# A change to a kernel

A Trainium2 kernel in raw Bass. Each change is traced through the code before it is run; then its result is given, and at the end why.

## The inputs

From the reference program:

~~~python
kernel_name = 'mk_lm_tower_d1_tok_ids1024_r4_bd6b4f'
~~~

The reference program's inputs, by name, type and shape:

~~~text
x: int32 [64, 128]
L0_tok_tw0: float32 [64, 256]
L0_tok_tw1: float32 [448, 256]
L0_tok_tw2: float32 [3584, 256]
L0_tok_tw3: float32 [46161, 256]
L0_tok_ts0: float32 [1, 256]
L0_tok_ts1: float32 [1, 256]
L0_tok_ts2: float32 [1, 256]
L0_tok_ts3: float32 [1, 256]
L0_attn_norm1_w: float32 [256]
L0_attn_in_proj_w: float32 [1064, 256]
L0_attn_conv_w: float32 [544, 1, 4]
L0_attn_conv_b: float32 [544]
L0_attn_A_param: float32 [8, 16]
L0_attn_dt_bias: float32 [8]
L0_attn_D_skip: float32 [8]
L0_attn_out_proj_w: float32 [256, 512]
L0_attn_out_proj_b: float32 [256]
L0_attn_norm2_w: float32 [256]
L0_attn_fc1_w: float32 [1024, 256]
L0_attn_fc1_b: float32 [1024]
L0_attn_fc2_w: float32 [256, 1024]
L0_attn_fc2_b: float32 [256]
L0_ffn_weight_int8: int8 [256, 256]
L0_ffn_weight_scale: float32 [256, 1]
L0_ffn_bias: float32 [256]
~~~

## The kernel

This version passes the check below. Parts that the changes do not touch are left out, as marked.

~~~python
from contextlib import ExitStack
import concourse.bass as bass
from concourse import mybir
from concourse.alu_op_type import AluOpType as ALU
ACT = mybir.ActivationFunctionType
AX = mybir.AxisListType
F32 = mybir.dt.float32
BF16 = mybir.dt.bfloat16
I32 = mybir.dt.int32
I8 = mybir.dt.int8
P = 128
SEQS, LEN, D = 64, 128, 256
KD = D // P
G = 4
GROUPS = SEQS // G
TOK = G * LEN
DIN, NST, HEADS, HP = 512, 16, 8, 64
# ... lines 18 to 24 stand in the diff
CL = LEN // CH
SC = G * CH
LANES = HG * SC
TIERS = [0, 64, 512, 4096, 50257]
LEVELS = [0.0, 127.0, 31.0, 7.0]
TIER3 = TIERS[4] - TIERS[3]
ROWS3 = TIER3 // P
REST3 = TIER3 - ROWS3 * P
STREAM = 12
FOLD = 6
TILES3 = ROWS3 // STREAM
RING = 6
GATHERS = 8
MAGIC = 12582912.0
RSQRT_SEED = 1597463007.0
DOWN40, DOWN80 = 2.0 ** -40, 2.0 ** -80
COLUMNS = (("a_eff", HG), ("omega", HG), ("neg_omega", HG), ("inv_a", HG), ("norm1", KD), ("norm2", KD),
           ("bc_tap", TAPS), ("bc_bias", 1), ("dt_bias", 1), ("u_tap", UT * TAPS), ("u_bias", UT), ("d_skip", UT),
           ("fc1_bias", FT), ("part0", 1), ("part1", 1), ("neg_part0", 1), ("eps6", 1), ("inv_levels", 4))
WIDTH = sum(n for _, n in COLUMNS)
class Signal:
    def __init__(self, sem, per):
        self.sem, self.per = sem, per
    def at(self, g, k=None):
        return g * self.per + (self.per if k is None else k)
def build(nc, a, out):
    with ExitStack() as ctx:
        def sb(name, shape, dt=F32):
            return ctx.enter_context(nc.sbuf_tensor(name, shape, dt))
        def sem(name):
            return ctx.enter_context(nc.semaphore(name))
# ... lines 56 to 62 stand in the diff
        w_q = sb("w_q", [P, KD, D], BF16)
# ... lines 64 to 70 stand in the diff
        fc2_b = sb("fc2_b", [P, D])
        tok = sb("tok", [P, 3, SEQS])
        off1 = sb("off1", [P, SEQS])
        rs1 = sb("rs1", [P, SEQS])
        mu3 = sb("mu3", [P, SEQS])
        rs3 = sb("rs3", [P, SEQS])
        gmax = sb("gmax", [P, G])
        small = sb("small", [P, 16])
        where = {}
        for name, n in COLUMNS:
            where[name] = (sum(w for _, w in where.values()), n)
        def c(name, i=0, rows=slice(0, P)):
            return cols[rows, where[name][0] + i:where[name][0] + i + 1]
        def cn(name, rows=slice(0, P)):
            s, n = where[name]
            return cols[rows, s:s + n]
        bank = [ctx.enter_context(nc.psum_tensor(f"bank{i}", [P, 512], F32)) for i in range(8)]
        tb, sbk, pj = bank[0:2], bank[2:4], bank[4:8]
        ids_in, const_in, weight_in = sem("ids_in"), sem("const_in"), sem("weight_in")
        rows_in = [sem(f"rows_in{i}") for i in range(RING)]
        gathered = [sem(f"gathered{i}") for i in range(SEQS // GATHERS)]
        tile_read = sem("tile_read")
        max_step = sem("max_step")
        hot_made, hot_T, hot_rows = sem("hot_made"), sem("hot_T"), sem("hot_rows")
        ts_row = sem("ts_row")
        peak_step = sem("peak_step")
        abs_made = sem("abs_made")
        w_late, w_scaled = sem("w_late"), sem("w_scaled")
        ts_used = sem("ts_used")
        ones_made = sem("ones_made")
        a_floored, a_rooted = sem("a_floored"), sem("a_rooted")
# ... lines 102 to 108 left out
        with ExitStack() as part:
            def tmp(name, shape, dt=F32):
                return part.enter_context(nc.sbuf_tensor(name, shape, dt))
# ... lines 112 to 121 left out
            w8 = tmp("w8", [P, KD, D // 4], I32)
# ... lines 123 to 138 left out
            WEIGHTS = ((w_in, "w_in"), (w8, "w_q"), (norm_sum, "norm_sum"), (causal, "causal"))
            QUADS = SEQS // 4
            PAIRS = SEQS // 2
            SETS = 3
            HOT_FROM = 8
            pair_bank = (bank[0], bank[1], bank[4], bank[5], bank[6], bank[7])
            block = part.enter_context(nc.Block())
            @block.sync
            def _(sp):
                sp.dma_start(ids[:], a["ids_t"]).then_inc(ids_in, 16)
                sp.dma_start(ts4[:], a["ts"]).then_inc(const_in, 16)
                sp.dma_start(tsb[:], a["ts_rows"]).then_inc(const_in, 16)
                sp.dma_start(cols[:], a["cols"]).then_inc(const_in, 16)
                sp.dma_start(ident[:], a["ident"]).then_inc(const_in, 16)
                for n, (src, np_, nr, _) in enumerate(tiles):
                    if n >= RING:
                        sp.wait_ge(tile_read, n - RING + 1)
                    sp.dma_start(ring[n % RING][0:np_, 0:nr, :], src).then_inc(rows_in[n % RING], 16)
                for dst, name in LATE:
                    sp.dma_start(dst[:], a[name]).then_inc(w_late, 16)
            @block.gpsimd
            def _(pool):
                pool.memset(ones[:], 1.0).then_inc(ones_made, 1)
# ... lines 162 to 169 left out
            def _(act):
# ... lines 171 to 174 left out
                def magnitude(n):
                    np_, nr = tiles[n][1:3]
                    act.wait_ge(rows_in[n % RING], 16 * (n // RING + 1))
                    act.activation(ring[n % RING][0:np_, 0:nr, :], ring[n % RING][0:np_, 0:nr, :], ACT.Abs) \
# ... lines 179 to 190 left out
            def _(pe):
                pe.wait_ge(const_in, 64)
                pe.wait_ge(hot_made, 5)
                def turn_tiers(q):
                    if q >= 2:
                        pe.wait_ge(hot_rows, q - 1)
                    for r in range(4):
                        last = pe.transpose(bank[2 + q % 2][0:4, r * P:(r + 1) * P], hot[:, 4 * q + r, :], ident[:])
                    last.then_inc(hot_T, 1)
                turn_tiers(0)
                turn_tiers(1)
                for q in range(QUADS):
                    pe.wait_ge(hot_rows, q + 1)
                    for n in (2 * q, 2 * q + 1):
                        if n >= 2 * SETS:
                            pe.wait_ge(ts_used, n - 2 * SETS + 1)
                        for r in range(2):
                            b = 2 * n + r
                            last = pe.matmul(pair_bank[n % (2 * SETS)][:, r * D:(r + 1) * D],
                                             hot4[:, q % 2, (b % 4) * P:(b % 4 + 1) * P], ts4[:],
                                             start=True, stop=True)
                        last.then_inc(ts_row, 1)
# ... lines 213 to 218 left out
                pe.matmul(bank[3][:, 0:4], ones[0:4, :], diag[:], start=True, stop=True).then_inc(maxT, 1)
            @block.vector
            def _(dve):
# ... lines 222 to 230 left out
                dve.tensor_scalar(hot[:, :, 0], ge[:, 1, :], -1.0, 1.0, ALU.mult, ALU.add).then_inc(hot_made, 1)
# ... lines 232 to 240 left out
                dve.tensor_tensor(small[:, 2:4], small[:, 2:4], small[:, 0:2], ALU.add).then_inc(newton, 1)
# ... lines 242 to 256 left out
                def fold_rows(np_, tier, t, r0, nr):
                    acc = peak[0:np_, tier - 1, 0:nr, :]
                    return dve.tensor_tensor(acc, ring[t][0:np_, r0:r0 + nr, :], acc, ALU.max)
                for n, (_, np_, nr, tier) in enumerate(tiles):
# ... lines 261 to 263 left out
                    for r0 in range(0, nr, FOLD):
                        if folds[0]:
                            dve.wait_ge(peak_step, folds[0])
                        last = fold_rows(np_, tier, n % RING, r0, min(FOLD, nr - r0))
                        if r0 + FOLD < nr:
                            last.then_inc(peak_step, 1)
                            folds[0] += 1
                    last.then_inc(tile_read, 1)
# ... lines 272 to 274 left out
                    if n == HOT_FROM + QUADS + 1:
                        dve.wait_ge(weight_in, 16 * len(WEIGHTS))
                        for k in range(KD):
                            dve.tensor_scalar(w_in[:, k, :], w_in[:, k, :], c("norm1", k), None, ALU.mult)
# ... lines 279 to 291 left out
                dve.wait_ge(tier_max, 2)
                dve.tensor_reduce(tmax[:, 1:4], colmax[:], AX.X, ALU.max, apply_absolute_value=True) \
                    .then_inc(max_step, 1)
                dve.wait_ge(maxT, 1)
                dve.tensor_reduce(tmaxr[:, 0:1], bank[2][0:4, 0:P], AX.X, ALU.max).then_inc(max_step, 1)
                dve.wait_ge(max_step, 4)
                dve.tensor_scalar(diag[:], ident[0:4, 0:4], tmaxr[:, 0:1], None, ALU.mult).then_inc(max_step, 1)
                n = 4
                dve.wait_ge(maxT, 2)
                dve.tensor_scalar(small[:, 4:8], bank[3][:, 0:4], 1e-8, None, ALU.max).then_inc(tok_step, 1)
                dve.wait_ge(tok_step, n + 1)
                dve.tensor_tensor(small[:, 8:12], small[:, 4:8], cn("inv_levels"), ALU.mult).then_inc(tok_step, 1)
                dve.wait_ge(tok_step, n + 2)
                dve.reciprocal(small[:, 12:16], small[:, 8:12]).then_inc(tok_step, 1)
                dve.wait_ge(tok_step, n + 3)
                n += 3
                for i in (1, 2, 3):
                    for dst, s in ((0, small[:, 12 + i:13 + i]), (1, small[:, 8 + i:9 + i])):
                        first = hot[:, :, 0] if i == 1 else tok[:, dst, :]
                        last = dve.scalar_tensor_tensor(tok[:, dst, :], hot[:, :, i], s, first, ALU.mult, ALU.add)
                    last.then_inc(tok_step, 1)
                    n += 1
                    dve.wait_ge(tok_step, n)
        LEAD = 3
        stage = ctx.enter_context(ExitStack())
        def sb(name, shape, dt=F32):
            return stage.enter_context(nc.sbuf_tensor(name, shape, dt))
        xr = sb("xr", [P, G, D])
        xT = sb("xT", [P, KD, TOK])
        mT = sb("mT", [P, KD, TOK])
        xl = sb("xl", [P, G, D])
# ... lines 323 to 332 stand in the diff
        rm = sb("rm", [P, CL, LANES])
        d_rep = sb("d_rep", [P, HG, TOK])
        b_rep = sb("b_rep", [P, TOK])
        c_rep = sb("c_rep", [P, TOK])
        bk = sb("bk", [P, CL, LANES])
        ends = sb("ends", [P, 4, SC])
        rm_end = sb("rm_end", [P, SC])
        Kf = sb("Kf", [P, HG * G, 2 * P])
        Qf = sb("Qf", [P, HG, TOK])
        qbd = [sb(f"qbd{i}", [P, CH, 4, CL]) for i in range(2)]
        MT = [sb(f"MT{i}", [P, CH, 4, CL]) for i in range(2)]
        uT = sb("uT", [P, UT, TOK])
        utok = sb("utok", [P, G, DIN])
        sq = utok[:].rearrange("p j f -> p (j f)")
        sz = sb("sz", [P, UT, TOK])
        gl = [sb(f"gl{i}", [P, TOK]) for i in range(LEAD)]
        ssq = sb("ssq", [P, 6, G])
        half = sb("half", [P, G])
        eps5 = sb("eps5", [P, G])
        eps6 = sb("eps6", [P, G])
# ... lines 353 to 359 stand in the diff
        ln = signal("ln", 9)
        xr_ready = signal("xr_ready", G)
        xr_T = signal("xr_T", KD)
        xT_ready = signal("xT_ready", KD)
        small_mm = signal("small_mm", 1)
        tap0 = signal("tap0", 1)
        dt_in = signal("dt_in", 2)
        cv = signal("cv", TAPS - 1)
        bc_silu = signal("bc_silu", 1)
        bc_sq = signal("bc_sq", 1)
        dt_act = signal("dt_act", 2)
        ss_mm = signal("ss_mm", 1)
        nrm_act = signal("nrm_act", 3)
        nrm_dve = signal("nrm_dve", 3)
        d_ready = signal("d_ready", 1)
        bc_ready = signal("bc_ready", 1)
        d_stored = signal("d_stored", 16)
        bc_stored = signal("bc_stored", 16)
        d_in = signal("d_in", 16 * 4 * HG)
        b_in = signal("b_in", 16 * 2 * 4)
        c_in = signal("c_in", 16 * 2 * 4)
        x_ready = signal("x_ready", 4)
        bk_ready = signal("bk_ready", HG)
        rec = signal("rec", 2 * CL)
        sq_ready = signal("sq_ready", 1)
        kq = signal("kq", 11)
        inverted = signal("inverted", 1)
        k_ready = signal("k_ready", 3)
        q_ready = signal("q_ready", HG)
        u_mm = signal("u_mm", UT)
        u_tap0 = signal("u_tap0", UT)
        u_cv = signal("u_cv", UT * (TAPS - 1))
# ... lines 392 to 408 left out
        xm_T = signal("xm_T", KD)
        xmT_ready = signal("xmT_ready", KD)
# ... lines 411 to 425 left out
        def dve_quantise(dve, g):
            tk = lambda i, j: tok[:, i, bass.ds(g * G + j, 1)]
            for j in range(G):
                dve.tensor_scalar(rows(g, j), rows(g, j), tk(0, j), tk(2, j), ALU.mult, ALU.add).then_inc(quant.sem, 1)
# ... lines 430 to 440 left out
        def pool_norm_factors(pool, g):
# ... lines 442 to 445 left out
            pool.tensor_tensor(lnst[:, 0, :], var, eps5[:], ALU.add).then_inc(ln.sem, 1)
# ... lines 447 to 453 left out
            pool.tensor_tensor(lnst[:, 3, :], lnst[:, 3, :], eps6[:], ALU.add).then_inc(ln.sem, 1)
# ... lines 455 to 458 left out
            pool.tensor_copy(rs1[:, bass.ds(g * G, G)], lnst[:, 1, :]).then_inc(ln.sem, 1)
            pool.tensor_tensor(off1[:, bass.ds(g * G, G)], mv[:, :, 0], lnst[:, 1, :], ALU.mult).then_inc(ln.sem, 1)
        def dve_rms_rows(dve, g):
            if since(g):
                dve.wait_ge(xr_T.sem, xr_T.at(g - 1))
            if since(g, 3):
                dve.wait_ge(xm_T.sem, xm_T.at(g - 3))
            dve.wait_ge(ln.sem, ln.at(g))
            for j in range(G):
                dve.tensor_scalar(xr[:, j, :], rows(g, j), mv[:, j, 0:1], lnst[:, 6, j:j + 1],
                                  ALU.subtract, ALU.mult).then_inc(xr_ready.sem, 1)
        def pe_transpose_rows(pe, g):
            pe.wait_ge(xr_ready.sem, xr_ready.at(g))
            if since(g, 2):
                pe.wait_ge(utok_ready.sem, utok_ready.at(g - 2))
            elif since(g):
                pe.wait_ge(nrm_act.sem, nrm_act.at(0, 1))
                pe.wait_ge(d_ready.sem, d_ready.at(0))
            for k in range(KD):
                for j in range(G):
                    last = pe.transpose(tb[k][:, j * LEN:(j + 1) * LEN], xr[:, j, k * P:(k + 1) * P], ident[:])
                last.then_inc(xr_T.sem, 1)
        def act_rows_T(act, g):
            if since(g):
                act.wait_ge(z_mm.sem, z_mm.at(g - 1))
            for k in range(KD):
                act.wait_ge(xr_T.sem, xr_T.at(g, k + 1))
                act.activation(xT[:, k, :], tb[k][:, :], ACT.Copy).then_inc(xT_ready.sem, 1)
        def project(pe, dst, c0, c1, done):
            for k in range(KD):
                last = pe.matmul(dst, w_in[:, k, c0:c1], xT[:, k, :], start=(k == 0), stop=(k == KD - 1))
# ... lines 490 to 577 stand in the diff
                    act.wait_ge(rec.sem, rec.at(g - 1))
                    act.wait_ge(bk_ready.sem, bk_ready.at(g - 1))
                act.wait_ge(d_in.sem, d_in.at(g))
            for hg in hgs:
                for part, w in ((0, "omega"), (1, "neg_omega")):
                    act.activation(X2[:, :, part, hg * SC:(hg + 1) * SC], chunks(d_rep[:, hg, :]), ACT.Copy,
                                   scale=c(w, hg)).then_inc(x_ready.sem, 1)
        def dve_bk(dve, g, hg):
            if hg == 0:
                if since(g):
                    dve.wait_ge(k_ready.sem, k_ready.at(g - 1))
                dve.wait_ge(x_ready.sem, x_ready.at(g))
                dve.wait_ge(b_in.sem, b_in.at(g))
            s = slice(hg * SC, (hg + 1) * SC)
            dve.scalar_tensor_tensor(bk[:, :, s], X2[:, :, 0, s], c("inv_a", hg), chunks(b_rep[:]),
                                     ALU.mult, ALU.mult).then_inc(bk_ready.sem, 1)
        def pool_recurrence(pool, g, steps):
            if steps[0] == 0:
                if since(g):
                    pool.wait_ge(kq.sem, kq.at(g - 1))
                    pool.wait_ge(k_ready.sem, k_ready.at(g - 1))
                pool.wait_ge(x_ready.sem, x_ready.at(g))
            for t in steps:
                if t:
                    pool.wait_ge(rec.sem, rec.at(g, 2 * t))
                pool.tensor_tensor(stp[:], Gs[:, t, ::-1, :], X2[:, t, :, :], ALU.mult).then_inc(rec.sem, 1)
                pool.wait_ge(rec.sem, rec.at(g, 2 * t + 1))
                pool.tensor_tensor(Gs[:, t + 1, :, :], Gs[:, t, :, :], stp[:], ALU.add).then_inc(rec.sem, 1)
        def act_squares(act, g):
            act.wait_ge(rec.sem, rec.at(g))
            if since(g):
                act.wait_ge(y_mm.sem, y_mm.at(g - 1))
            act.activation(sq.rearrange("p (t a l) -> p t a l", t=CL, a=2), Gs[:, 1:, :, :], ACT.Square, scale=DOWN40) \
# ... lines 611 to 615 left out
        def dve_keys(dve, g):
            dve.wait_ge(sq_ready.sem, sq_ready.at(g))
            sq4 = sq.rearrange("p (t a l) -> p t a l", t=CL, a=2)
            dve.tensor_tensor(rm[:], sq4[:, :, 0, :], sq4[:, :, 1, :], ALU.add).then_inc(kq.sem, 1)
# ... lines 620 to 635 left out
            for hg in range(HG):
                dve.tensor_tensor(Qf[:, hg, :].rearrange("p (s t) -> p s t", t=CL),
                                  Gs[:, 1:, 0, hg * SC:(hg + 1) * SC].rearrange("p t s -> p s t"),
# ... lines 639 to 643 left out
            dve.scalar_tensor_tensor(ends[:, 2, :], ends[:, 0, :], c("part1"), ends[:, 2, :], ALU.mult, ALU.add)
            dve.scalar_tensor_tensor(ends[:, 3, :], ends[:, 0, :], c("neg_part0"), ends[:, 3, :],
                                     ALU.mult, ALU.add).then_inc(kq.sem, 1)
            dve.wait_ge(kq.sem, kq.at(g, 8))
            t1 = sq[:, 0:2 * SC * CL].rearrange("p (a s t) -> p a s t", a=2, s=SC)
            bcast = lambda i: ends[:, i, :].unsqueeze(2).to_broadcast([P, SC, CL])
# ... lines 650 to 652 left out
            dve.tensor_tensor(t1[:, 0], t1[:, 0], t1[:, 1], ALU.add).then_inc(kq.sem, 1)
# ... lines 654 to 657 left out
        def dve_queries(dve, g):
            dve.wait_ge(inverted.sem, inverted.at(g))
            for hg in range(HG):
                q = Qf[:, hg, :].rearrange("p (s t) -> p s t", t=CL)
                dve.scalar_tensor_tensor(q, rm[:, :, hg * SC:(hg + 1) * SC].rearrange("p t s -> p s t"), DOWN80, q,
                                         ALU.mult, ALU.mult).then_inc(q_ready.sem, 1)
        def pe_u(pe, g):
            for f in range(UT):
                if since(g):
                    pe.wait_ge(gate1.sem, gate1.at(g - 1, f + 1))
                project(pe, pj[f][:, :], DIN + f * P, DIN + (f + 1) * P, u_mm.sem)
        def act_u_tap0(act, g):
            for f in range(UT):
# ... lines 671 to 673 left out
                act.activation(uT[:, f, :], pj[f][:, :], ACT.Identity, bias=c("u_bias", f),
                               scale=c("u_tap", f * TAPS + TAPS - 1)).then_inc(u_tap0.sem, 1)
        def dve_conv_u(dve, g, tiles):
            n = tiles[0] * (TAPS - 1)
            for i in range(1, TAPS):
                for f in tiles:
                    ps = pj[f][:, :].rearrange("p (s t) -> p s t", s=G)
                    acc = uT[:, f, :].rearrange("p (s t) -> p s t", s=G)
# ... lines 682 to 685 left out
                    dve.scalar_tensor_tensor(acc[:, :, i:], ps[:, :, 0:LEN - i],
                                             c("u_tap", f * TAPS + TAPS - 1 - i), acc[:, :, i:],
                                             ALU.mult, ALU.add).then_inc(u_cv.sem, 1)
                    n += 1
        def u_convolved(f):
            return (TAPS - 2) * 2 + f + 1 if f < 2 else (f + 1) * (TAPS - 1)
        def act_silu_u(act, g, tiles):
            for f in tiles:
                act.wait_ge(u_cv.sem, u_cv.at(g, u_convolved(f)))
                act.activation(uT[:, f, :], uT[:, f, :], ACT.Silu).then_inc(u_ready.sem, 1)
        def pe_z(pe, g, f):
            pe.wait_ge(u_cv.sem, u_cv.at(g, u_convolved(f)))
            project(pe, pj[f][:, :], f * P, (f + 1) * P, z_mm.sem)
        def act_silu_z(act, g, tiles):
            if tiles[0] == 0 and since(g):
                act.wait_ge(o_mm.sem, o_mm.at(g - 1))
            for f in tiles:
                act.wait_ge(z_mm.sem, z_mm.at(g, f + 1))
                act.activation(sz[:, f, :], pj[f][:, :], ACT.Silu).then_inc(z_ready.sem, 1)
        def pe_u_T(pe, g, staged, j):
            if j == 0:
                pe.wait_ge(u_ready.sem, u_ready.at(g))
                if staged is not None:
                    pe.wait_ge(nrm_act.sem, nrm_act.at(staged, 1))
# ... lines 710 to 712 left out
            for f in range(UT):
                last = pe.transpose(tb[j % 2][:, f * P:(f + 1) * P], uT[:, f, j * LEN:(j + 1) * LEN], ident[:])
            last.then_inc(u_T.sem, 1)
        def act_utok(act, g):
# ... lines 717 to 719 left out
            for j in range(G):
                act.wait_ge(u_T.sem, u_T.at(g, j + 1))
                act.activation(utok[:, j, :], tb[j % 2][:, :], ACT.Copy).then_inc(utok_ready.sem, 1)
        def dve_layer_norm(dve, g):
# ... lines 724 to 727 left out
            for j in range(G):
                dve.scalar_tensor_tensor(xl[:, j, :], rows(g, j), rs1[:, bass.ds(g * G + j, 1)], out_b[:],
                                         ALU.mult, ALU.add).then_inc(xl_ready.sem, 1)
        def act_q_blocks(act, g, which):
# ... lines 732 to 735 left out
            for i in which:
                hg, j = divmod(i, G)
                if i >= 2:
                    act.wait_ge(s_mm.sem, s_mm.at(g, i - 1))
                for hh in range(4):
                    own = slice(32 * hh, 32 * hh + 32)
                    act.activation(qbd[i % 2][own, :, hh, :],
                                   Qf[own, hg, j * LEN:(j + 1) * LEN].rearrange("p (c t) -> p c t", c=CH), ACT.Copy) \
                        .then_inc(qbd_ready.sem, 1)
        def pe_scores(pe, g, i):
            hg, j = divmod(i, G)
# ... lines 747 to 752 left out
            for ch in range(CH):
                last = pe.matmul(sbk[i % 2][:, ch * 4 * CL:(ch + 1) * 4 * CL], Kf[:, hg * G + j, ch * P:(ch + 1) * P],
                                 qbd[i % 2][:, ch, :, :], start=True, stop=True)
            last.then_inc(s_mm.sem, 1)
        def dve_mask(dve, g, i):
# ... lines 758 to 762 left out
            dve.tensor_tensor(MT[i % 2][:], sbk[i % 2][:, :].rearrange("p (c h t) -> p c h t", c=CH, h=4),
                              causal[:].unsqueeze(2).to_broadcast([P, CH, 4, CL]), ALU.mult).then_inc(m_ready.sem, 1)
        def pe_scan_out(pe, g, i):
            hg, j = divmod(i, G)
# ... lines 767 to 772 left out
            for hh in range(4):
                head = 4 * hg + hh
                last = pe.matmul(pj[head // 2][64 * (head % 2):64 * (head % 2) + 64, j * LEN:(j + 1) * LEN],
                                 utok[:, j, head * HP:(head + 1) * HP], MT[i % 2][:, :, hh, :], start=True, stop=True)
            last.then_inc(y_mm.sem, 1)
        def dve_gate(dve, g):
            for f in range(UT):
                dve.wait_ge(y_mm.sem, y_mm.at(g, G * (f // 2 + 1)))
                dve.scalar_tensor_tensor(uT[:, f, :], uT[:, f, :], c("d_skip", f), pj[f][:, :], ALU.mult, ALU.add) \
# ... lines 782 to 786 left out
        def pe_out(pe, g):
            pe.wait_ge(m_ready.sem, m_ready.at(g))
            for n in range(2):
                for j in (2 * n, 2 * n + 1):
                    for f in range(UT):
                        if j == 0:
                            pe.wait_ge(yg_ready.sem, yg_ready.at(g, f + 1))
                        last = pe.matmul(sbk[n][:, (j % 2) * D:(j % 2 + 1) * D], sz[:, f, j * LEN:(j + 1) * LEN],
                                         w_out[:, f, :], start=(f == 0), stop=(f == UT - 1))
                last.then_inc(o_mm.sem, 1)
        def dve_x2(dve, g, n):
            dve.wait_ge(xl_ready.sem, xl_ready.at(g))
            dve.wait_ge(o_mm.sem, o_mm.at(g, n + 1))
            for j in (2 * n, 2 * n + 1):
                dve.scalar_tensor_tensor(xl[:, j, :], sbk[n][:, (j % 2) * D:(j % 2 + 1) * D],
                                         off1[:, bass.ds(g * G + j, 1)], xl[:, j, :], ALU.subtract, ALU.add) \
                    .then_inc(x2_ready.sem, 1)
        def act_sum_squares(act, g, n):
            if n == 0 and since(g):
                act.wait_ge(f2_mm.sem, f2_mm.at(g - 1))
            for j in (2 * n, 2 * n + 1):
                act.wait_ge(x2_ready.sem, x2_ready.at(g, j + 1))
                act.activation(gl[n][:, (j % 2) * D:(j % 2 + 1) * D], xl[:, j, :], ACT.Square,
                               accum_out=ssq[:, 0, j:j + 1]).then_inc(ssq_ready.sem, 1)
        def dve_rms(dve, g):
            dve.wait_ge(ssq_ready.sem, ssq_ready.at(g))
            dve.tensor_scalar(ssq[:, 1, :], ssq[:, 0, :], 1.0 / D, 1e-6, ALU.mult, ALU.add).then_inc(rsq.sem, 1)
# ... lines 814 to 817 left out
            dve.tensor_scalar(ssq[:, 2, :].bitcast(I32), ssq[:, 3, :].bitcast(I32), -1.0, RSQRT_SEED,
                              ALU.mult, ALU.add).then_inc(rsq.sem, 1)
            n = 3
            for _ in range(3):
# ... lines 822 to 827 left out
                dve.scalar_tensor_tensor(ssq[:, 2, :], ssq[:, 4, :], 1.5, ssq[:, 2, :], ALU.add, ALU.mult) \
                    .then_inc(rsq.sem, 1)
                n += 3
        def act_rms_rows(act, g, staged):
# ... lines 832 to 835 left out
            for j in range(G):
                act.activation(xr[:, j, :], xl[:, j, :], ACT.Copy, scale=ssq[:, 2, j:j + 1]).then_inc(xm_ready.sem, 1)
        def pe_mlp_T(pe, g):
            pe.wait_ge(xm_ready.sem, xm_ready.at(g))
            for k in range(KD):
                for j in range(G):
                    last = pe.transpose(sbk[k][:, j * LEN:(j + 1) * LEN], xr[:, j, k * P:(k + 1) * P], ident[:])
                last.then_inc(xm_T.sem, 1)
        def act_mlp_T(act, g):
            for k in range(KD):
                act.wait_ge(xm_T.sem, xm_T.at(g, k + 1))
                act.activation(mT[:, k, :], sbk[k][:, :], ACT.Copy).then_inc(xmT_ready.sem, 1)
        def pe_fc1(pe, g, n, scanned):
# ... lines 849 to 855 left out
            for k in range(KD):
                last = pe.matmul(pj[n % 4][:, :], w_fc1[:, k, n * P:(n + 1) * P], mT[:, k, :],
                                 start=(k == 0), stop=(k == KD - 1))
            last.then_inc(f1_mm.sem, 1)
        def act_gelu(act, g, n):
# ... lines 861 to 865 left out
            act.activation(gl[n % LEAD][:], pj[n % 4][:, :], ACT.Gelu_apprx_tanh, bias=c("fc1_bias", n)) \
                .then_inc(gelu.sem, 1)
        def pe_fc2(pe, g, n):
# ... lines 869 to 871 left out
            for j in range(G):
                last = pe.matmul(sbk[j // 2][:, (j % 2) * D:(j % 2 + 1) * D], gl[n % LEAD][:, j * LEN:(j + 1) * LEN],
                                 w_fc2[:, n, :], start=(n == 0 and j % 2 == 0), stop=(n == FT - 1),
                                 skip_group_check=True)
                if n == FT - 1 and j == 1:
                    last.then_inc(f2_mm.sem, 1)
            last.then_inc(f2_mm.sem, 1)
        def pool_residual(pool, g):
            pool.wait_ge(x2_ready.sem, x2_ready.at(g))
            pool.tensor_tensor(rows(g, 0, G), rows(g, 0, G), xl[:].rearrange("p j c -> p (j c)"), ALU.add) \
                .then_inc(hx.sem, 1)
            pool.drain()
            pool.tensor_tensor(rows(g, 0, G).rearrange("p (j c) -> p j c", j=G),
                               rows(g, 0, G).rearrange("p (j c) -> p j c", j=G),
                               fc2_b[:].unsqueeze(1).to_broadcast([P, G, D]), ALU.add).then_inc(hx.sem, 1)
        def dve_h2(dve, g):
            dve.wait_ge(hx.sem, hx.at(g))
            for n in range(2):
                dve.wait_ge(f2_mm.sem, f2_mm.at(g, FT + n))
                dve.tensor_tensor(rows(g, 2 * n, 2), sbk[n][:, :], rows(g, 2 * n, 2), ALU.add) \
# ... lines 892 to 902 left out
        def pool_rstd3(pool, g):
# ... lines 904 to 906 left out
            pool.tensor_tensor(lnst[:, 5, :], mv3[:, :, 1], eps5[:], ALU.add).then_inc(ln3.sem, 1)
# ... lines 908 to 1015 left out
        def dve_turn(dve):
            def turn(g, first, second, third, nxt):
# ... lines 1018 to 1060 left out
                if first:
                    for hg in range(HG):
                        dve_bk(dve, g, hg)
# ... lines 1064 to 1084 left out
        with nc.Block() as block:
            @block.sync
            def _(sp):
                def turn(g, first, second, third, nxt):
                    if first:
                        sp_replicate(sp, g)
                turns(sp, turn)
            @block.tensor
            def _(pe):
                pe.wait_ge(w_late, 16 * len(LATE_WEIGHTS))
                pe.wait_ge(w_scaled, KD)
                pe_turn(pe)
            @block.scalar
            def _(act):
                act.wait_ge(w_late, 16 * len(LATE_WEIGHTS))
                for k in range(KD):
                    act.activation(w_fc1[:, k, :], w_fc1[:, k, :], ACT.Copy, scale=c("norm2", k)).then_inc(w_scaled, 1)
                act_turn(act)
            @block.vector
            def _(dve):
                dve.tensor_copy(Gs[:, 0, 0, :], c("part0").to_broadcast([P, LANES]))
                dve.tensor_copy(Gs[:, 0, 1, :], c("part1").to_broadcast([P, LANES]))
# ... lines 1107 to 1110 left out
                dve.memset(eps6[:], 1e-6)
# ... lines 1112 to 1119 left out
        with ExitStack() as part:
            def tmp(name, shape, dt=F32):
                return part.enter_context(nc.sbuf_tensor(name, shape, dt))
            f32q = [tmp(f"f32q{i}", [P, G, D]) for i in range(2)]
            whole = [tmp(f"whole{i}", [P, G, D], BF16) for i in range(2)]
            wholeT = [tmp(f"wholeT{i}", [P, KD, TOK], BF16) for i in range(2)]
            accT = [tmp(f"accT{i}", [P, KD, TOK]) for i in range(2)]
# ... lines 1127 to 1129 left out
            q_cols = tmp("q_cols", [P, 2, KD])
# ... lines 1131 to 1139 left out
            acc_mm = signal("acc_mm", KD)
            accT_ready = signal("accT_ready", KD)
# ... lines 1142 to 1145 left out
            block = part.enter_context(nc.Block())
# ... lines 1147 to 1155 left out
            def _(sp):
                def store(g, b, i):
                    sp.wait_ge(res_ready.sem, res_ready.at(g))
                    sp.dma_start(out_v[:, bass.ds(g * G, G), :], res[b][:]).then_inc(stored[b].sem, 16)
                sp.dma_start(q_cols[:], a["q_cols"]).then_inc(q_cols_in, 16)
                twice(sp, store)
                for b in range(2):
                    sp.wait_ge(stored[b].sem, stored[b].at(GROUPS // 2 - 1))
            @block.tensor
            def _(pe):
# ... lines 1166 to 1168 left out
                pe.matmul(bank[1][:, 0:1], ones[0:1, :], xmax[0:1, 1:2], start=True, stop=True).then_inc(gm_T, 1)
                rowsT = [bank[x][:, :].bitcast(BF16) for x in range(2)]
                acc = [bank[2:4], bank[4:6]]
                back = bank[6:8]
                def turn_in(g, b):
                    pe.wait_ge(rounded.sem, rounded.at(g))
                    for k in range(KD):
                        for j in range(G):
                            last = pe.transpose(rowsT[b][:, k * TOK + j * LEN:k * TOK + (j + 1) * LEN],
                                                whole[b][:, j, k * P:(k + 1) * P], ident_b[:])
                    last.then_inc(whole_T.sem, 1)
                def multiply(g, b, i):
# ... lines 1181 to 1183 left out
                    for n in range(KD):
                        for k in range(KD):
                            last = pe.matmul(acc[b][n][:, :], w_q[:, k, n * P:(n + 1) * P], wholeT[b][:, k, :],
                                             start=(k == 0), stop=(k == KD - 1))
                        last.then_inc(acc_mm.sem, 1)
                def turn_back(g, b, i):
# ... lines 1190 to 1192 left out
                    for half in range(2):
                        for j in (0, 1):
                            for n in range(KD):
                                t = (2 * half + j) * LEN
                                last = pe.transpose(back[half][:, j * D + n * P:j * D + (n + 1) * P],
                                                    accT[b][:, n, t:t + LEN], ident[:])
                        last.then_inc(out_T.sem, 1)
# ... lines 1200 to 1225 left out
            def _(act):
                def centre(g, b, i):
                    if later(i):
                        act.wait_ge(rounded.sem, rounded.at(g - 2))
                    act.activation(f32q[b][:, G - 1, :], rows(g, G - 1), ACT.Identity,
                                   bias=off_q[:, bass.ds(g * G + G - 1, 1)],
                                   scale=rs_q[:, bass.ds(g * G + G - 1, 1)]).then_inc(centred.sem, 1)
# ... lines 1233 to 1238 left out
                def scale(g, b, i):
                    if later(i):
                        act.wait_ge(out_T.sem, out_T.at(g - 2))
                    for n in range(KD):
                        act.wait_ge(acc_mm.sem, acc_mm.at(g, n + 1))
                        act.activation(accT[b][:, n, :], bank[2 * b + 2 + n][:, :], ACT.Identity,
                                       scale=q_cols[:, 0, n:n + 1], bias=q_cols[:, 1, n:n + 1]) \
# ... lines 1246 to 1253 left out
                scale(0, 0, 0)
                centre(3, 1, 1)
                take_T(2, 0, 1)
                scale(1, 1, 0)
                with act.Fori(2, GROUPS // 2) as i:
                    centre(i * 2, 0, i)
                    take_T(i * 2 - 1, 1, i)
                    scale(i * 2 - 2, 0, i)
                    centre(i * 2 + 1, 1, i)
                    take_T(i * 2, 0, i)
                    scale(i * 2 - 1, 1, i)
                take_T(GROUPS - 1, 1, 1)
                scale(GROUPS - 2, 0, 1)
                scale(GROUPS - 1, 1, 1)
            @block.vector
            def _(dve):
# ... lines 1270 to 1283 left out
                def round_rows(g, b, i):
# ... lines 1285 to 1289 left out
                    for n in range(2):
# ... lines 1291 to 1293 left out
                        s = slice(2 * n, 2 * n + 2)
                        dve.tensor_scalar(whole[b][:, s, :], f32q[b][:, s, :], MAGIC, MAGIC,
                                          ALU.add, ALU.subtract).then_inc(rounded.sem, 1)
                def add_rows(g, b, i):
                    if later(i):
                        dve.wait_ge(stored[b].sem, stored[b].at(i - 1))
                    for n in range(2):
                        dve.wait_ge(out_T.sem, out_T.at(g, n + 1))
                        dve.tensor_tensor(res[b][:, 2 * n:2 * n + 2, :].rearrange("p j c -> p (j c)"),
                                          bank[6 + n][:, :], rows(g, 2 * n, 2), ALU.add) \
# ... lines 1304 to 1313 left out
                    add_rows(i * 2 - 2, 0, i - 1)
                    round_rows(i * 2 + 2, 0, i + 1)
                    add_rows(i * 2 - 1, 1, i - 1)
                round_rows(GROUPS - 1, 1, 1)
                add_rows(GROUPS - 4, 0, GROUPS // 2 - 2)
                add_rows(GROUPS - 3, 1, GROUPS // 2 - 2)
                add_rows(GROUPS - 2, 0, GROUPS // 2 - 1)
                add_rows(GROUPS - 1, 1, GROUPS // 2 - 1)
def kernel(x, L0_tok_tw0, L0_tok_tw1, L0_tok_tw2, L0_tok_tw3, L0_tok_ts0, L0_tok_ts1, L0_tok_ts2, L0_tok_ts3,
           L0_attn_norm1_w, L0_attn_in_proj_w, L0_attn_conv_w, L0_attn_conv_b, L0_attn_A_param, L0_attn_dt_bias,
           L0_attn_D_skip, L0_attn_out_proj_w, L0_attn_out_proj_b, L0_attn_norm2_w, L0_attn_fc1_w, L0_attn_fc1_b,
           L0_attn_fc2_w, L0_attn_fc2_b, L0_ffn_weight_int8, L0_ffn_weight_scale, L0_ffn_bias):
    import numpy as np
    import concourse.bacc as bacc
    from concourse.bass_utils import run_bass_kernel_spmd
    x = np.asarray(x)
    f = {n: np.asarray(v) for n, v in locals().items() if n.startswith("L0_")}
    def wide(w):
        return np.ascontiguousarray(w.reshape(-1, P, w.shape[1]).transpose(1, 0, 2))
    def tall(v):
        return v.reshape(-1, P).T
    def rows(v):
        return np.ascontiguousarray(np.broadcast_to(v.reshape(1, -1), (P, v.size)))
    def column(n):
        return np.zeros((P, n), np.float32)
    head, part, n = np.meshgrid(np.arange(4), np.arange(2), np.arange(NST), indexing="ij")
    head, part, n = head.ravel(), part.ravel(), n.ravel()
    A = f["L0_attn_A_param"]
    taps = f["L0_attn_conv_w"][:, 0, :]
    cols = {k: column(w) for k, w in COLUMNS}
    for hg in range(HG):
# ... lines 1345 to 1353 stand in the diff
    cols["fc1_bias"][:] = tall(f["L0_attn_fc1_b"])
    cols["part0"][:, 0] = part == 0
    cols["part1"][:, 0] = part == 1
    cols["neg_part0"][part == 0, 0] = -1.0
    cols["eps6"][:] = 1e-6
    cols["inv_levels"][:, 1:4] = np.float32(1.0) / np.array(LEVELS[1:4], np.float32)
    s, t = np.arange(P)[:, None, None], np.arange(LEN).reshape(1, CH, CL)
    ids = x.astype(np.int32) if x.dtype != np.int32 else x
    ts = np.concatenate([f[f"L0_tok_ts{i}"] for i in range(4)])
    arrays = {
        "table": np.concatenate([f[f"L0_tok_tw{i}"] for i in range(4)]),
        "ids_t": np.ascontiguousarray(ids.T),
        "ts": ts,
# ... lines 1367 to 1375 stand in the diff
        "w_q": wide(f["L0_ffn_weight_int8"].T).view(np.int32),
        "out_b": rows(f["L0_attn_out_proj_b"]),
        "fc2_b": rows(f["L0_attn_fc2_b"]),
        "q_cols": np.stack([tall(f["L0_ffn_weight_scale"]), tall(f["L0_ffn_bias"])], axis=1),
    }
    nc = bacc.Bacc("TRN2", target_bir_lowering=False, num_devices=1)
    a = {k: nc.dram_tensor(f"in_{k}", v.shape, mybir.dt.from_np(v.dtype), kind="ExternalInput").ap()
         for k, v in arrays.items()}
    out = nc.dram_tensor("out", (SEQS, LEN, D), F32, kind="ExternalOutput").ap()
    build(nc, a, out)
    r = run_bass_kernel_spmd(nc, [{f"in_{k}": v for k, v in arrays.items()}], core_ids=[0])
    return r.results[0]["out"]
~~~

## The check

Each version is built for the chip and then run in the instruction-level simulator with its race detector on. The run must end, and the outputs must be finite and agree with the reference within bounds. A version can fail by a data race, a semaphore race, a deadlock, NaN or inf, wrong values, a read of memory that it has not written, or a refusal by the build. The simulator fills memory that was never written with NaN and refuses most reads of bytes that still belong to an earlier tile.

## Change 1, to the kernel above

~~~diff
--- before.py
+++ after.py
@@ -18,7 +18,7 @@
 UT = DIN // P
 FF = 4 * D
 FT = FF // P
-SMALL = 2 * NST + HEADS
+SMALL = 2 * NST
 TAPS = 4
 HG = 2
 CH = 2
@@ -56,7 +56,7 @@
         def signal(name, per):
             return Signal(sem(name), per)
         h = sb("h", [P, SEQS * D])
-        w_in = sb("w_in", [P, KD, 2 * DIN + SMALL])
+        w_in = sb("w_in", [P, KD, 2 * DIN + 2 * SMALL])
         w_out = sb("w_out", [P, UT, D])
         w_fc1 = sb("w_fc1", [P, KD, FF])
         w_fc2 = sb("w_fc2", [P, FT, D])
@@ -64,7 +64,7 @@
         ident = sb("ident", [P, P])
         ident_b = sb("ident_b", [P, P], BF16)
         ones = sb("ones", [P, P])
-        norm_sum = sb("norm_sum", [2 * NST, P])
+        norm_sum = sb("norm_sum", [P, P])
         causal = sb("causal", [P, CH, CL])
         cols = sb("cols", [P, WIDTH])
         out_b = sb("out_b", [P, D])
@@ -323,10 +323,13 @@
         mv = sb("mv", [P, G, 2])
         st = sb("st", [P, G, 6])
         lnst = sb("lnst", [P, 8, G])
-        bc = sb("bc", [SMALL, TOK])
-        bsq = sb("bsq", [SMALL, TOK])
-        nrm = sb("nrm", [2 * NST, TOK])
-        bcd = sb("bcd", [SMALL, TOK])
+        bc = sb("bc", [P, LEN])
+        bsq = sb("bsq", [P, LEN])
+        nrm = sb("nrm", [P, LEN])
+        bcd = sb("bcd", [P, LEN])
+        dt = sb("dt", [P, LEN])
+        soft = sb("soft", [P, LEN])
+        dd = sb("dd", [P, LEN])
         X2 = sb("X2", [P, CL, 2, LANES])
         Gs = sb("Gs", [P, CL + 1, 2, LANES])
         stp = sb("stp", [P, 2, LANES])
@@ -353,7 +356,8 @@
         st3 = sb("st3", [P, G, 6])
         mv3 = sb("mv3", [P, G, 2])
         mx3 = sb("mx3", [P, G])
-        scan_rows = nc.dram_tensor("scan_rows", (SMALL, TOK), F32, kind="Internal").ap()
+        bc_rows = nc.dram_tensor("bc_rows", (G, SMALL, LEN), F32, kind="Internal").ap()
+        d_rows = nc.dram_tensor("d_rows", (G, SMALL, LEN), F32, kind="Internal").ap()
         begun = sem("begun")
         quant = signal("quant", 2 * G)
         bn = signal("bn", G)
@@ -490,88 +494,93 @@
             last.then_inc(done, 1)
         def pe_small(pe, g):
             pe.wait_ge(xT_ready.sem, xT_ready.at(g))
-            project(pe, tb[0][0:SMALL, :], 2 * DIN, 2 * DIN + SMALL, small_mm.sem)
-        BC = slice(0, 2 * NST)
-        DT = slice(2 * NST, SMALL)
+            for part in range(2):
+                c0 = 2 * DIN + part * SMALL
+                for k in range(KD):
+                    for j in range(G):
+                        last = pe.matmul(tb[part][SMALL * j:SMALL * (j + 1), 0:LEN],
+                                         w_in[:, k, c0:c0 + SMALL], xT[:, k, j * LEN:(j + 1) * LEN],
+                                         start=(k == 0), stop=(k == KD - 1), skip_group_check=True)
+            last.then_inc(small_mm.sem, 1)
         def act_small_in(act, g):
-            ps = tb[0]
+            bc_in, dt_raw = tb[0][:, 0:LEN], tb[1][:, 0:LEN]
             act.wait_ge(small_mm.sem, small_mm.at(g))
-            act.activation(bc[BC, :], ps[BC, :], ACT.Identity, bias=c("bc_bias", 0, BC), scale=c("bc_tap", TAPS - 1, BC)) \
+            act.activation(bc[:], bc_in, ACT.Identity, bias=c("bc_bias"), scale=c("bc_tap", TAPS - 1)) \
                 .then_inc(tap0.sem, 1)
-            act.activation(bc[DT, :], ps[DT, :], ACT.Identity, bias=c("dt_bias", 0, DT)).then_inc(dt_in.sem, 1)
-            act.activation(bsq[DT, :], ps[DT, :], ACT.Abs, bias=c("dt_bias", 0, DT)).then_inc(dt_in.sem, 1)
+            act.activation(dt[:], dt_raw, ACT.Identity, bias=c("dt_bias")).then_inc(dt_in.sem, 1)
+            act.activation(soft[:], dt_raw, ACT.Abs, bias=c("dt_bias")).then_inc(dt_in.sem, 1)
         def act_small_dt(act, g):
             act.wait_ge(dt_in.sem, dt_in.at(g))
-            act.activation(bsq[DT, :], bsq[DT, :], ACT.Exp, scale=-1.0).then_inc(dt_act.sem, 1)
+            act.activation(soft[:], soft[:], ACT.Exp, scale=-1.0).then_inc(dt_act.sem, 1)
             act.wait_ge(dt_act.sem, dt_act.at(g, 1))
-            act.activation(bsq[DT, :], bsq[DT, :], ACT.Ln, bias=1.0).then_inc(dt_act.sem, 1)
+            act.activation(soft[:], soft[:], ACT.Ln, bias=1.0).then_inc(dt_act.sem, 1)
         def act_small_silu(act, g):
             act.wait_ge(cv.sem, cv.at(g))
-            act.activation(bc[BC, :], bc[BC, :], ACT.Silu).then_inc(bc_silu.sem, 1)
+            act.activation(bc[:], bc[:], ACT.Silu).then_inc(bc_silu.sem, 1)
             act.wait_ge(bc_silu.sem, bc_silu.at(g))
-            act.activation(bsq[BC, :], bc[BC, :], ACT.Square).then_inc(bc_sq.sem, 1)
+            act.activation(bsq[:], bc[:], ACT.Square).then_inc(bc_sq.sem, 1)
         def act_small_norm(act, g):
             act.wait_ge(ss_mm.sem, ss_mm.at(g))
-            act.activation(bsq[BC, :], tb[1][BC, :], ACT.Identity, bias=c("eps6", 0, BC)).then_inc(nrm_act.sem, 1)
+            act.activation(bsq[:], tb[1][:, LEN:2 * LEN], ACT.Identity, bias=c("eps6")).then_inc(nrm_act.sem, 1)
         def act_small_rsqrt(act, g):
             act.preload_act_table_set("natural_log_exp_and_others")
             act.wait_ge(nrm_act.sem, nrm_act.at(g, 1))
-            act.activation(nrm[:], bsq[BC, :], ACT.Ln).then_inc(nrm_act.sem, 1)
+            act.activation(nrm[:], bsq[:], ACT.Ln).then_inc(nrm_act.sem, 1)
             act.wait_ge(nrm_act.sem, nrm_act.at(g, 2))
             act.activation(nrm[:], nrm[:], ACT.Exp, scale=-0.5).then_inc(nrm_act.sem, 1)
         def dve_conv_small(dve, g):
-            ps = tb[0][BC, :].rearrange("p (s t) -> p s t", s=G)
-            acc = bc[BC, :].rearrange("p (s t) -> p s t", s=G)
             dve.wait_ge(tap0.sem, tap0.at(g))
             for i in range(1, TAPS):
                 if i > 1:
                     dve.wait_ge(cv.sem, cv.at(g, i - 1))
-                dve.scalar_tensor_tensor(acc[:, :, i:], ps[:, :, 0:LEN - i], c("bc_tap", TAPS - 1 - i, BC),
-                                         acc[:, :, i:], ALU.mult, ALU.add).then_inc(cv.sem, 1)
+                dve.scalar_tensor_tensor(bc[:, i:], tb[0][:, 0:LEN - i], c("bc_tap", TAPS - 1 - i), bc[:, i:],
+                                         ALU.mult, ALU.add).then_inc(cv.sem, 1)
         def pe_ss(pe, g):
             pe.wait_ge(bc_sq.sem, bc_sq.at(g))
-            pe.matmul(tb[1][:, :], norm_sum[:], bsq[BC, :], start=True, stop=True).then_inc(ss_mm.sem, 1)
+            pe.matmul(tb[1][:, LEN:2 * LEN], norm_sum[:], bsq[:], start=True, stop=True).then_inc(ss_mm.sem, 1)
         def dve_d(dve, g):
             if since(g):
                 dve.wait_ge(d_stored.sem, d_stored.at(g - 1))
             dve.wait_ge(dt_act.sem, dt_act.at(g))
-            dve.scalar_tensor_tensor(bcd[DT, :], bc[DT, :], 0.0, bsq[DT, :], ALU.max, ALU.add) \
+            dve.scalar_tensor_tensor(dd[:], dt[:], 0.0, soft[:], ALU.max, ALU.add) \
                 .then_inc(d_ready.sem, 1)
         def dve_bc(dve, g):
             if since(g):
                 dve.wait_ge(bc_stored.sem, bc_stored.at(g - 1))
             dve.wait_ge(nrm_act.sem, nrm_act.at(g))
-            dve.scalar_tensor_tensor(bcd[BC, :], nrm[:], -0.5, nrm[:], ALU.mult, ALU.mult).then_inc(nrm_dve.sem, 1)
+            dve.scalar_tensor_tensor(bcd[:], nrm[:], -0.5, nrm[:], ALU.mult, ALU.mult).then_inc(nrm_dve.sem, 1)
             dve.wait_ge(nrm_dve.sem, nrm_dve.at(g, 1))
-            dve.tensor_tensor(bcd[BC, :], bsq[BC, :], bcd[BC, :], ALU.mult).then_inc(nrm_dve.sem, 1)
+            dve.tensor_tensor(bcd[:], bsq[:], bcd[:], ALU.mult).then_inc(nrm_dve.sem, 1)
             dve.wait_ge(nrm_dve.sem, nrm_dve.at(g, 2))
-            dve.scalar_tensor_tensor(nrm[:], bcd[BC, :], 1.5, nrm[:], ALU.add, ALU.mult).then_inc(nrm_dve.sem, 1)
+            dve.scalar_tensor_tensor(nrm[:], bcd[:], 1.5, nrm[:], ALU.add, ALU.mult).then_inc(nrm_dve.sem, 1)
             dve.wait_ge(nrm_dve.sem, nrm_dve.at(g, 3))
-            dve.tensor_tensor(bcd[BC, :], bc[BC, :], nrm[:], ALU.mult).then_inc(bc_ready.sem, 1)
+            dve.tensor_tensor(bcd[:], bc[:], nrm[:], ALU.mult).then_inc(bc_ready.sem, 1)
         def sp_replicate(sp, g):
             sp.wait_ge(d_ready.sem, d_ready.at(g))
             if since(g):
                 sp.wait_ge(d_in.sem, d_in.at(g - 1))
                 sp.wait_ge(x_ready.sem, x_ready.at(g - 1))
-            sp.dma_start(scan_rows[DT, :], bcd[DT, :]).then_inc(d_stored.sem, 16)
+            sp.dma_start(d_rows.rearrange("j r t -> (j r) t"), dd[:]).then_inc(d_stored.sem, 16)
             sp.wait_ge(d_stored.sem, d_stored.at(g))
             for hg in range(HG):
                 for head in range(4):
-                    row = 2 * NST + 4 * hg + head
-                    sp.dma_start(d_rep[32 * head:32 * head + 32, hg, :],
-                                 scan_rows[row:row + 1, :].to_broadcast([32, TOK])).then_inc(d_in.sem, 16)
+                    row = 4 * hg + head
+                    sp.dma_start(d_rep[32 * head:32 * head + 32, hg, :].rearrange("p (j t) -> p j t", j=G),
+                                 d_rows[:, row:row + 1, :].rearrange("j r t -> r j t").to_broadcast([32, G, LEN])) \
+                        .then_inc(d_in.sem, 16)
             sp.wait_ge(bc_ready.sem, bc_ready.at(g))
             if since(g):
                 sp.wait_ge(b_in.sem, b_in.at(g - 1))
                 sp.wait_ge(c_in.sem, c_in.at(g - 1))
-            sp.dma_start(scan_rows[BC, :], bcd[BC, :]).then_inc(bc_stored.sem, 16)
+            sp.dma_start(bc_rows.rearrange("j r t -> (j r) t"), bcd[:]).then_inc(bc_stored.sem, 16)
             sp.wait_ge(bc_stored.sem, bc_stored.at(g))
             if since(g):
                 sp.wait_ge(bk_ready.sem, bk_ready.at(g - 1))
                 sp.wait_ge(kq.sem, kq.at(g - 1))
             for rep, row, arrived in ((b_rep, 0, b_in), (c_rep, NST, c_in)):
                 for k in range(P // NST):
-                    sp.dma_start(rep[k * NST:(k + 1) * NST, :], scan_rows[row:row + NST, :]).then_inc(arrived.sem, 16)
+                    sp.dma_start(rep[k * NST:(k + 1) * NST, :].rearrange("p (j t) -> p j t", j=G),
+                                 bc_rows[:, row:row + NST, :].rearrange("j r t -> r j t")).then_inc(arrived.sem, 16)
         def act_rep(act, g, hgs):
             if hgs[0] == 0:
                 if since(g):
@@ -1345,9 +1354,10 @@
         cols["a_eff"][:, hg] = A[4 * hg + head, n]
     cols["norm1"][:] = tall(f["L0_attn_norm1_w"])
     cols["norm2"][:] = tall(f["L0_attn_norm2_w"])
-    cols["bc_tap"][0:2 * NST] = taps[DIN:]
-    cols["bc_bias"][0:2 * NST, 0] = f["L0_attn_conv_b"][DIN:]
-    cols["dt_bias"][2 * NST:SMALL, 0] = f["L0_attn_dt_bias"]
+    cols["bc_tap"][:] = np.tile(taps[DIN:], (G, 1))
+    cols["bc_bias"][:, 0] = np.tile(f["L0_attn_conv_b"][DIN:], G)
+    for j in range(G):
+        cols["dt_bias"][SMALL * j:SMALL * j + HEADS, 0] = f["L0_attn_dt_bias"]
     cols["u_tap"][:] = taps[:DIN].reshape(UT, P, TAPS).transpose(1, 0, 2).reshape(P, UT * TAPS)
     cols["u_bias"][:] = tall(f["L0_attn_conv_b"][:DIN])
     cols["d_skip"][:] = tall(np.repeat(f["L0_attn_D_skip"], HP))
@@ -1367,9 +1377,9 @@
         "ts_rows": np.ascontiguousarray(np.broadcast_to(ts[None, 1:], (P, 3, D))),
         "cols": np.concatenate([cols[k] for k, _ in COLUMNS], axis=1),
         "ident": np.eye(P, dtype=np.float32),
-        "norm_sum": np.kron(np.eye(2, P // NST, dtype=np.float32), np.ones((NST, NST), np.float32)),
+        "norm_sum": np.kron(np.eye(P // NST, dtype=np.float32), np.ones((NST, NST), np.float32)),
         "causal": (s <= t).astype(np.float32),
-        "w_in": wide(f["L0_attn_in_proj_w"].T),
+        "w_in": wide(np.pad(f["L0_attn_in_proj_w"].T, ((0, 0), (0, SMALL - HEADS)))),
         "w_out": wide(f["L0_attn_out_proj_w"].T),
         "w_fc1": wide(f["L0_attn_fc1_w"].T),
         "w_fc2": wide(f["L0_attn_fc2_w"].T),
~~~

### Trace

1. The hunks in order.
- `SMALL` goes from 40 to 32.
- `w_in` goes from 1064 to 1088 columns per k.
- `norm_sum` goes from [32,128] to [128,128].
- `bc`, `bsq`, `nrm`, `bcd` become [128,128]; `dt`, `soft`, `dd` are new.
- `scan_rows` is split into `bc_rows` and `d_rows`, each (4,32,128).
- `pe_small` writes `tb[0]` and `tb[1]` columns 0:128, one 32-partition quadrant per sequence.
- The ACT, DVE, PE and SP helpers use whole tiles; `pe_ss` moves to `tb[1][:, 128:256]`.
- The host tiles `bc_tap` and `bc_bias`, places `dt_bias`, widens `norm_sum` and pads `w_in`.

2. Weight columns. P=128, LEN=128, DIN=512. Part 0 has c0 = 1024 and reads 1024:1056, the 16 B and 16 C columns. Part 1 has c0 = 1056 and reads 1056:1088. The source has 2*512+32+8 = 1064 columns and `np.pad` adds 32-8 = 24, so 1088. Head columns are 1056:1064 and the rest zero. `w_in[:, k, :]` is scaled over its full width, and the tile and DRAM array have the same shape. No unwritten column is read.

3. Is the interleaved accumulation in `pe_small` sound? For part 0, k=0, j=0..3 write partitions 0:32, 32:64, 64:96, 96:128 with `start=True`; then k=1 adds to each. All four groups are open in one bank together. The Trainium skill's PSUM page says a starting matmul clears bits in the bank only over the 32-partition quadrants it writes, and groups in different quadrants are independent. Start partition 32j and M=32 meet quadrants exactly, so j=1's start leaves j=0's bits set. Each k=1 matmul accumulates over the same 128 columns. `skip_group_check=True` covers the group check. The operands are [128,32] stationary and [128,128] moving, and the output starts at 0/32/64/96, a legal column tile. All use the full K, so no different row tiles meet in one bank.

4. May PE write `tb[1]` in `pe_small`? It earlier held the transposed rows. `pe.wait_ge(xT_ready.sem, xT_ready.at(g))` needs KD=2 increments, one per `act.activation(xT[:, k, :], tb[k][:, :], ...)`, so both banks have been read. `small_mm` has period 1, and its single increment sits on the last matmul (part 1, k=1, j=3). PE matmuls finish in program order, so ACT's wait covers both banks.

5. Can `pe_ss` collide with ACT reading `dt_raw` in `tb[1]`? This is a new sharing of one bank: columns 0:128 are read by Identity and Abs, columns 128:256 written by PE. `pe_ss` waits on `bc_sq`, carried by the Square. The Square waits on `bc_silu`, the Silu on `cv` at 3, the first convolution on `tap0`. `tap0` precedes Identity and Abs in `act_small_in`, so that data chain alone does not prove Abs finished. But Silu and Square are on ACT behind them if `act_small_in(g)` is called before `act_small_silu(g)`. The call list is left out. The opposite order would have ACT wait on `cv`, which needs `tap0` from the later call, so it could not run. ACT's queue is strict FIFO according to the same skill page, and Silu's in-order execution comes after Abs. The intervening Silu completes before Square begins, by `bc_silu`. The collision does not arise. The `start=True` clear touches bits, not the dt data, and nothing accumulates onto columns 0:128 again.

6. Convolution. DVE reads `tb[0][:, 0:LEN - i]` and updates `bc[:, i:]`; i=1 covers 127 columns, i=3 covers 125. Each partition holds one sequence, so no tap crosses a sequence. ACT meanwhile reads `tb[1]`, another bank. `tap0` closes ACT's read of `tb[0]`, and `cv` has period 3.

7. When are the banks reused? `pe_u_T` with a staged group waits `nrm_act.at(staged, 1)`, the Identity reading `tb[1][:, LEN:2 * LEN]`. It follows ss_mm, Square, Silu and all three `cv` steps, so reads of `tb[0]` and `tb[1]` are behind it. `pe_transpose_rows` for g=1 waits `nrm_act.at(0,1)` and `d_ready.at(0)`, the latter covering both dt reads through `dt_in`. For g>=2 it waits `utok_ready.at(g-2)`. The staged arguments are in the omitted turns, but both banks were already protected by the same waits and every new read precedes `nrm_act` 1 on ACT.

8. Norm. `norm_sum` = kron(eye(8), ones(16,16)) is [128,128]. Partition 32j+r sums its own B or C block of 16 for sequence j. `bsq` is fully written by Square. The Identity overwriting `bsq` waits `ss_mm`, so PE has read it. `eps6` is set on all partitions. `nrm` is written by Ln and Exp before `dve_bc` waits for 3.

9. dt path. `dt` is written by Identity and `soft` by Abs, then Exp and Ln; `dve_d` waits `dt_act.at(g)` = 2 per group. Zero padded rows give exp(0)=1 and ln 2, finite. `dt_bias` is at 32j:32j+8, matching heads 0..7. `dd` is rewritten only after `d_stored.at(g - 1)`. Does `dt` at g race with `dve_d(g-1)`? No direct wait stands in `act_small_in`. The path is DVE's in-order `xr_ready` for g, then PE transposes, `xT_ready`, `small_mm`. Whether `dve_rms_rows(g)` follows `dve_d(g-1)` is in omitted lines; the renamed storage has the same accessors as the old `bc[DT]` and `bsq[DT]`, and no wait was removed.

10. DMA shapes. `bc_rows.rearrange("j r t -> (j r) t")` is [128,128], row 32j+r, matching `bcd`. Reads of rows 0:16 or 16:32 become [16,4,128], into `rep` viewed [16,4,128]: correct (j,t) order. `d_rows[:, row:row+1, :]` becomes [1,4,128], broadcast to [32,4,128], rows 0..7. SBUF dim 0 steps one partition, later dims stay in the row. `d_in` still totals 8 DMAs x 16 = 128; `b_in` and `c_in` 128 each. Stores wait for the previous loads by `d_in.at(g-1)`, `b_in.at(g-1)`, `c_in.at(g-1)`; loads wait the store's full count.

11. Space. The stage loses 4x2048 = 8192 bytes and gains 7x512 = 3584. `w_in` adds 2x24x4 = 192 bytes in every phase; `norm_sum` keeps 512 per partition. The first phase's total cannot be formed because its tiles are omitted. All new DVE operands start at partition 0 and all `c(...)` scalars of the activations are full [128,1].

12. No fault follows from the printed lines. The riskiest new access is `pe_ss` writing `tb[1]` after dt was read from the same bank; ACT's FIFO with `bc_silu` and `bc_sq` closes it. The remaining doubt is the omitted turn order and the 192 bytes. The forecast is a pass.

Verdict before the run: it passes the check (chance of passing: 85 in 100).

### Result

The version passed the check. It also gave the right result on a Trainium2 chip.

## Why change 1 passed

A near version failed with a data race:

~~~text
PsumBankConflict: PSUM bank conflict (core 0): DVE READ(bank0) and the earlier Activation READ(bank0) both use PSUM bank 0, partitions 0-31, and nothing orders them: the earlier instruction is Activation instruction #63 and engine DVE is only synchronized with Activation instructions through #61.
Prior Instruction I-2321 : ACT Activation out=[dt.float32@soft_set:[[128, 128], [1, 128]]] in=[dt.float32@bank0_set+128:[[512, 128], [1, 128]], dt.float32@cols_set+17:[[58, 128], [1, 1]], 1, 0] func=ActivationFunctionType.Abs  update:S[dt_in]++1
[cut]
~~~

From that version to this one:

~~~diff
--- before.py
+++ after.py
@@ -499,10 +499,10 @@
                 for k in range(KD):
                     for j in range(G):
-                        last = pe.matmul(tb[0][SMALL * j:SMALL * (j + 1), part * LEN:(part + 1) * LEN],
+                        last = pe.matmul(tb[part][SMALL * j:SMALL * (j + 1), 0:LEN],
                                          w_in[:, k, c0:c0 + SMALL], xT[:, k, j * LEN:(j + 1) * LEN],
                                          start=(k == 0), stop=(k == KD - 1), skip_group_check=True)
             last.then_inc(small_mm.sem, 1)
         def act_small_in(act, g):
-            bc_in, dt_raw = tb[0][:, 0:LEN], tb[0][:, LEN:2 * LEN]
+            bc_in, dt_raw = tb[0][:, 0:LEN], tb[1][:, 0:LEN]
             act.wait_ge(small_mm.sem, small_mm.at(g))
             act.activation(bc[:], bc_in, ACT.Identity, bias=c("bc_bias"), scale=c("bc_tap", TAPS - 1)) \
@@ -522,5 +522,5 @@
         def act_small_norm(act, g):
             act.wait_ge(ss_mm.sem, ss_mm.at(g))
-            act.activation(bsq[:], tb[1][:, 0:LEN], ACT.Identity, bias=c("eps6")).then_inc(nrm_act.sem, 1)
+            act.activation(bsq[:], tb[1][:, LEN:2 * LEN], ACT.Identity, bias=c("eps6")).then_inc(nrm_act.sem, 1)
         def act_small_rsqrt(act, g):
             act.preload_act_table_set("natural_log_exp_and_others")
@@ -538,5 +538,5 @@
         def pe_ss(pe, g):
             pe.wait_ge(bc_sq.sem, bc_sq.at(g))
-            pe.matmul(tb[1][:, 0:LEN], norm_sum[:], bsq[:], start=True, stop=True).then_inc(ss_mm.sem, 1)
+            pe.matmul(tb[1][:, LEN:2 * LEN], norm_sum[:], bsq[:], start=True, stop=True).then_inc(ss_mm.sem, 1)
         def dve_d(dve, g):
             if since(g):
~~~

The tightest place is the overlap between `dve_conv_small` and the two dt reads on ACT. DVE waits only for `tap0`, which the first Identity increments, and then reads `tb[0][:, 0:LEN - i]`. The next two ACT instructions, Identity and Abs over `dt_raw`, are ordered with it by nothing. That is harmless because `dt_raw` is `tb[1][:, 0:LEN]`, another bank, filled by `tb[part][SMALL * j:SMALL * (j + 1), 0:LEN]`.

The near version kept `dt_raw` in `tb[0][:, LEN:2 * LEN]`. Its message shows Abs reading `bank0_set+128`, with DVE synchronized through instruction #61 while Abs is #63. By code order #61 is likely the `tap0` Identity and the DVE read likely the first convolution step; the message does not print the latter. Disjoint columns do not help: the Trainium skill's PSUM page says two engines on one bank and 32-partition quadrant collide, reads against reads included, and the message applies that rule.

Before the change both parts lay in `tb[0]`, but `BC` was partitions 0 to 31 and `DT` 32 to 39, different quadrants. Spreading both over 128 partitions removed that separation; the second bank restores it. A chip run of the near version: not run.

The trace in hindsight. Step 6 decided it: "ACT meanwhile reads `tb[1]`, another bank", with `tap0` closing the ACT read of `tb[0]`. The near version's message names the Abs of that pair against a DVE read of the same bank. Step 12 put `pe_ss` first among the risks; step 5 closes that access, but the near run failed at the DVE read instead.

Recounted: 1024+32+32 = 1088 columns, 8 x 16 = 128 per load semaphore, 4 x 2048 = 8192 bytes lost and 7 x 512 = 3584 gained, 2 x 24 x 4 = 192 more for `w_in`.

Steps 5, 7 and 9 leaned on omitted turn order and step 11 on an unformed space total; the pass settles those doubts for this version.

To carry over. When a change spreads tiles that shared a PSUM bank in different 32-partition quadrants over all 128 partitions, check each pair of engines reading that bank, reads against reads included: disjoint columns do not separate them, so they need another bank or a wait.
